# A change to a kernel

A Trainium2 kernel in Tile. Each change is traced through the code before it is run; then its result is given, and at the end why.

## The inputs

From the reference program:

~~~python
kernel_name = 'mk_adj_preln_d4_adj_64_1405c8'
~~~

The reference program's inputs, by name, type and shape:

~~~text
x: float32 [8, 2048, 64]
adj: float32 [2048, 2048]
L0_gnn_embedding: float32 [2048, 16]
L0_gnn_weight: float32 [16, 3, 64, 64]
L0_gnn_bias: float32 [16, 64]
L1_gnn_intervention_value: float32 [1, 64]
L1_gnn_W1: float32 [64, 128]
L1_gnn_b1: float32 [64]
L1_gnn_W2: float32 [64, 64]
L1_gnn_b2: float32 [64]
L2_gnn_w_nl: float32 [64, 2]
L2_gnn_b_nl: float32 [64]
L2_gnn_w_out: float32 [64, 64]
L2_gnn_b_out: float32 [64]
L3_gnn_a: float32 [128, 1]
~~~

## The kernel

This version passes the check below. Parts that the changes do not touch are left out, as marked.

~~~python
from contextlib import ExitStack, nullcontext
import concourse.bass as bass
import concourse.tile as tile
from concourse import mybir
from concourse.masks import make_identity
from concourse._compat import with_exitstack
F32 = mybir.dt.float32
F32R = mybir.dt.float32r
BF16 = mybir.dt.bfloat16
I32 = mybir.dt.int32
U8 = mybir.dt.uint8
U16 = mybir.dt.uint16
# ... lines 13 to 20 left out
def kernel_body(tc: tile.TileContext, *args):
    nc = tc.nc
    with tc.tile_pool(name="flagp", bufs=1) as flagp:
# ... lines 24 to 31 left out
        self._nc, self.on = tc.nc, ()
# ... lines 33 to 51 left out
def uniform_path(
# ... lines 53 to 68 left out
    b_out: bass.AP,
    a: bass.AP,
    out: bass.AP,
):
    nc = InOrder(tc)
    P = 128
    B, N, C = x.shape
    NP = B // 2
    NCH = N // P
    NB = N // 512
    D, K = weight.shape[0], weight.shape[1]
    DG = 512 // C
    G2 = 2 * NCH
    dram = ctx.enter_context(tc.tile_pool(name="dram", bufs=1, space=bass.MemoryType.DRAM))
    pro, prx = ExitStack(), ExitStack()
    psums = [pro.enter_context(tc.tile_pool(name="psump", bufs=1, space=bass.MemoryType.PSUM))]
    consts = ctx.enter_context(tc.tile_pool(name="consts", bufs=1))
    adjp = ctx.enter_context(tc.tile_pool(name="adjp", bufs=1))
    small = ctx.enter_context(tc.tile_pool(name="small", bufs=2))
# ... lines 88 to 94 stand in the diff
        return BT[:, m] if m < KEEP else BTs[m - KEEP]
    def btf(m):
        return BT.bitcast(F32)[:, m] if m < KEEP else BTs[m - KEEP].bitcast(F32)
    xs = [dram.tile([P, NCH, 2 * C], F32, name=f"xs{p}") for p in range(NP)]
    hs = [dram.tile([P, NCH, 2 * C], F32, name=f"hs{p}") for p in range(NP)]
    crowD = dram.tile([1, N], F32, name="crowD")
# ... lines 101 to 108 stand in the diff
    ] for layer in range(2)]
    def bank(tag, name):
        return psums[-1].tile([P, 512], F32, tag=tag, name=name)
    def keep_warm(tag, times):
        warm = bank(tag, "warm")
        for _ in range(times):
            nc.tensor.matmul(warm[:, :P], ones, ones, start=True, stop=True)
    def block(tag, name, bufs):
        return work.tile([P, 4, 2 * C], F32, tag=tag, name=name, bufs=bufs)
    ident = consts.tile([P, P], F32, name="ident")
    nc.gpsimd.memset(ident, 0.0)
    order = [nc.gpsimd.affine_select(
        out=ident, in_=ident, compare_op=ALU.not_equal, fill=1.0, base=0,
        pattern=[[-1, P]], channel_multiplier=1,
# ... lines 123 to 128 stand in the diff
        return slice(4 * nb, 4 * nb + 4)
    def rows_of(a, m):
        return a.rearrange("(b p t) n -> b t p n", p=P, t=4)[m // 4, m % 4]
# ... lines 132 to 137 left out
    def load_x(layer, p, nb, queue=nc.sync):
        acc = block("acc", f"acc_{layer}_{p}_{nb}", 2)
        fill_x(acc, layer, p, nb, queue)
        return acc
    def fill_x(acc, layer, p, nb, queue=nc.sync):
        if layer == 0:
            return queue.dma_start(runs(acc), runs_of(x, p, nb))
        return queue.dma_start(acc, xs[p][:, part(nb), :])
    def load_h(p, nb, name, pool):
        t = pool.tile([P, 4, 2 * C], F32, tag="hb", name=f"hb_{name}", bufs=hbufs[-1])
        nc.sync.dma_start(t, hs[p][:, part(nb), :])
        return t
# ... lines 150 to 162 left out
    def load_planes(layer, p, nb, pool):
        t = pool.tile([P, 512], F32, tag="hb", name=f"pt_{layer}_{p}_{nb}", bufs=hbufs[-1])
        pt = bits(t).rearrange("f (s n) -> f s n", s=2)
# ... lines 166 to 178 left out
    def load_crow(nb, name, tag="crow"):
        t = work.tile([P, 512], F32, tag=tag, name=f"crow_{name}", bufs=2)
        nc.sync.dma_start(t, crowD[:, nb * 512:(nb + 1) * 512].to_broadcast([P, 512]))
        return t
# ... lines 183 to 188 left out
    pending, later = [], []
    powers, firsts, variances, scales = [], [], [], []
    squares, lows, stored, products = [], [], [], []
    ahead = []
    def norm_stages(xt, name, done, out_):
        z = block("z", f"z_{name}", 3)
        g = groups(z)
        mean = small.tile([P, 8], F32, name="mean")
        nc.vector.tensor_reduce(each(mean), nodes(xt), axis=AX.X, op=ALU.add)
        for e in range(2):
            firsts.append(nc.vector.scalar_tensor_tensor(
                split(z)[:, :, e], each(mean)[:, :, e, None].to_broadcast([P, 4, C]), -1.0 / C,
                nodes(xt)[:, :, e], op0=ALU.mult, op1=ALU.add
            ))
        sq = block("sq", f"sq_{name}", 1)
        squares.append(nc.scalar.activation(sq, z, AF.Square))
        yield
        var = small.tile([P, 8], F32, name="var", bufs=3)
        nc.vector.tensor_reduce(var, groups(sq), axis=AX.X, op=ALU.add)
        variances.append(
            nc.vector.tensor_scalar(var, var, 1.0 / C, EPS, op0=ALU.mult, op1=ALU.add)
        )
        rstd = small.tile([P, 8], F32, name="rstd", bufs=3)
        powers.append(nc.gpsimd.tensor_tensor(rstd, var, mhalf, op=ALU.pow))
        yield
        h = z if out_ is None else out_
        scales.append(nc.vector.scalar_tensor_tensor(
            groups(h), g, 0.0, rstd[:, :, None].to_broadcast([P, 8, C]), op0=ALU.max, op1=ALU.mult
        ))
        done(h)
        yield
    def norm_relu(xt, name, done, out_=None):
        n = norm_stages(xt, name, done, out_)
        next(n)
        pending.append([n, 2])
    def go_on():
        with tc.issue_after(ahead.pop().ins) if ahead else nullcontext():
            for e in list(pending):
                next(e[0])
                e[1] -= 1
                if e[1] == 0:
                    pending.remove(e)
        if lastp:
            split_next()
        ahead.clear()
        if later:
            later.pop(0)()
    def all_done():
        while pending:
            go_on()
    copies, joined = [], []
    lastp = []
    hbufs = [2]
    def halves(src, name, pool=None, later=None):
        pool, bufs = (mids[-1], 6) if pool is None else (pool, 4)
        Hq = pool.tile([P, 4, 2 * C], F32R, tag="H", name=f"H_{name}", bufs=bufs)
        Lq = pool.tile([P, 4, 2 * C], F32R, tag="L", name=f"L_{name}", bufs=bufs)
        Hv, Lv = (split(a) if len(src.shape) == 4 else a for a in (Hq, Lq))
        copies.append(nc.scalar.copy(Hv, src))
        def rest():
            lows.append(nc.vector.tensor_tensor(Lv, src, Hv.bitcast(F32), op=ALU.subtract))
        rest() if later is None else later.append(rest)
        return Hq, Lq
    def scaled(ps, out, crow):
        crow, to = (a.rearrange("p (t q) -> p t q", t=4) for a in (crow, out))
# ... lines 254 to 258 left out
    def product(hl, nb, name, out, crow, fill={}, tag="mm"):
        ps = bank(tag, f"bv_{name}")
        chunks(ps, hl, nb, range(NCH), fill)
        return scaled(ps, out, crow)
    def chunks(ps, hl, nb, ms, fill={}):
        for m in ms:
            for i in range(2):
                nc.tensor.matmul(
                    ps, hl[m // 4][i][:, m % 4, :], bt(m)[:, nb * 512:(nb + 1) * 512],
                    start=(m == 0 and i == 0), stop=(m == NCH - 1 and i == 1),
                )
            if m in fill:
                fill[m]()
    def transposed(src, name):
        pt = psums[-1].tile([P, 4, P], F32, tag="tr", name=f"pt_{name}")
        for t in range(4):
            nc.tensor.transpose(pt[:, t, :], src(t), ident)
        return pt
    def to_feat(h, out, name):
        pt = transposed(lambda t: h[:, t, :], name)
        nc.scalar.copy(out, pt.rearrange("p t n -> p (t n)"))
# ... lines 280 to 282 left out
    def term(k, name):
        if k == 1:
            return l0t.tile([P, 512], F32, tag="t1", name=name, bufs=4)
        return l0f.tile([P, 512], F32, tag="tf", name=name, bufs=3)
    def t_rows(k, p, nb):
# ... lines 288 to 303 stand in the diff
    prox = prx.enter_context(tc.tile_pool(name="prox", bufs=1))
    emb = consts.tile([P, NCH, D], F32, name="emb")
    norm_order = tuple((p, nb) for nb in range(NB) for p in range(2))
    x01, x0s, loads = [], [], []
    def load_x01(queue):
        p, nb = norm_order[len(x01)]
        nm = f"x_{p}_{nb}"
        if p == 1:
            t = term(1, nm).rearrange("p (j f) -> p j f", j=4)
        else:
            t = block("acc" if nb < 2 else "crow", nm, 2)
# ... lines 315 to 318 left out
    cols = consts.tile([P, NCH, 1], F32, name="cols")
# ... lines 320 to 342 left out
    def sign(m):
        def half(hf):
            part_ = slice(hf * (N // 2), (hf + 1) * (N // 2))
            signs.append(nc.scalar.activation(bt(m)[:, part_], btf(m)[:, part_], AF.Sign))
        for hf in range(2):
            behind_a(lambda: half(hf), signs)
    crows = []
    def make_crow(nb):
        pg = transposed(lambda t: cols[:, 4 * nb + t, :].to_broadcast([P, P]), f"c_{nb}")
        tag = "crow" if nb < 2 else "acc"
        crow = work.tile([P, 512], F32, tag=tag, name=f"crow_{nb}", bufs=2)
# ... lines 354 to 399 left out
    def back(src, p, nb):
        pt = transposed(lambda t: src[:, t * P:(t + 1) * P], f"t1_{p}_{nb}")
        return halves(pt, f"t1_{p}_{nb}")
# ... lines 403 to 412 left out
    def stage(k, i):
        p, nb = norm_order[k]
# ... lines 415 to 422 left out
        if i == 1:
            behind_v(lambda: next(norms[k]))
        else:
            behind_a(lambda: behind_v(lambda: next(norms[k])), (squares, None, copies)[i])
# ... lines 427 to 434 left out
    def step(p, m, banks):
        for i in range(2):
            for nb, ps in enumerate(banks):
                last = nc.tensor.matmul(
                    ps, hls[p][m // 4][i][:, m % 4, :], bt(m)[:, nb * 512:(nb + 1) * 512],
                    start=(m == 0 and i == 0), stop=(m == NCH - 1 and i == 1),
# ... lines 441 to 447 stand in the diff
    pool_loads(order[0], (
        (row, 0), (row, 1), (xb, 2), (row, 2), (row, 3), (xb, 3), (row, 4),
# ... lines 450 to 455 left out
    behind_a(lambda: signs.append(nc.scalar.activation(
        bt(0)[:, :N // 2], btf(0)[:, :N // 2], AF.Sign
    )), signs)
    stage(0, 2)
    behind_v(lambda: signs.append(nc.vector.tensor_scalar(
        bt(0)[:, N // 2:], btf(0)[:, N // 2:], 0.0, None, op0=ALU.is_gt
# ... lines 462 to 508 left out
    t1T, hl1 = [], []
    for nb in range(NB):
# ... lines 511 to 518 left out
    for nb in range(3):
        to_TD(banks[1][nb], nb)
    nm = "0_1_3a"
    tx = work.tile([P, 512], F32, tag="z", name=f"t1T_{nm}", bufs=3)
    ps = bank("b1", f"bv_{nm}")
    for m in range(NCH):
        if m in (2, 7, 12):
            go_back(1 + m // 5)
        for i in range(2):
            nc.tensor.matmul(
                ps, hls[1][m // 4][i][:, m % 4, :], bt(m)[:, 3 * 512:],
                start=(m == 0 and i == 0), stop=(m == NCH - 1 and i == 1),
            )
    scaled(ps, tx, crows[3])
    store_t(1, 1, 3, tx)
    ahead.clear()
# ... lines 535 to 537 left out
    psums.append(tip.enter_context(tc.tile_pool(
        name="psumt", bufs=2, space=bass.MemoryType.PSUM, reuse_waits="tile"
    )))
# ... lines 541 to 547 stand in the diff
            t.rearrange("p (b c) -> p b c", b=2),
            bass.AP(tensor=src.tensor, offset=src.offset, ap=[[0, P], [0, 2], [1, C]]),
        )
    def col(src, width, name, t=None):
        t = consts.tile([P, width], F32, name=name) if t is None else t
        for hf in range(2):
            nc.sync.dma_start(t[hf * C:(hf + 1) * C, :], src)
        return t
    b2r = consts.tile([P, C], F32, name="b2r")
    nc.sync.dma_start(b2r, b2[None, :].to_broadcast([P, C]))
    b1c = consts.tile([P, 1], F32, name="b1c")
    b1s = consts.tile([P, 1], F32, name="b1s")
    def make_weights():
        col(b1[:, None], 1, "b1c", b1c)
        b2c = col(b2[:, None], 1, "b2c")
# ... lines 563 to 576 stand in the diff
        ps = psums[-1].tile([P, 4, P], F32, tag="tr", name="wP")
        b2b, bnb = b2c.to_broadcast([P, P]), bnl.to_broadcast([P, P])
# ... lines 579 to 594 stand in the diff
    w1e = consts.tile([P, P], F32, name="w1e")
    ivt = consts.tile([P, 1], F32, name="ivt")
    def feat(i, name):
        if i == 0:
            return term(1, name)
        return lastp[0].tile([P, 512], F32, tag="fm", name=name, bufs=4)
    two = (slice(0, C), slice(C, P))
    mapped = []
    def back_two(fTs, wmat, name):
        ps = psums[-1].tile([P, 2, 512], F32, tag="big", name=f"bn_{name}")
        for i, fT in enumerate(fTs):
            for t in range(4):
                for hf in range(2):
                    for bb in range(2):
                        at = t * P + hf * C
                        mapped.append(nc.tensor.matmul(
                            ps[two[hf], bb, (4 * i + t) * C:(4 * i + t + 1) * C],
                            fT[two[bb], at:at + C], wmat[two[bb], two[bb]],
# ... lines 613 to 616 left out
        ps = bank("mm", f"bn_{name}").rearrange("p (t f) -> p t f", t=4)
# ... lines 618 to 623 left out
    def begin_next(n, q):
# ... lines 625 to 627 left out
        nm = f"{layer}_{p}_{q}"
        hl, gT = ops.setdefault(n, ([], []))
# ... lines 630 to 632 left out
        pt = turned.pop(q) if q in turned else load_planes(1, p, q, lastp[0])
# ... lines 634 to 637 left out
    def first_operand(q):
        hl, gT = ops[0]
        hl.append(halves(back_whole(gT[q], w1e, f"u_{q}"), f"u_{q}"))
    def halve_two(n, q):
        if n < NP:
            hl, gT = ops[n]
            ps = back_two(gT[q:q + 2], w1e, f"u_{n}_{q}")
            for i in range(2):
                hl.append(halves(ps[:, 4 * i:4 * i + 4], f"u_{n}_{q + i}"))
    def rows4(r, times=4):
        return r.rearrange("p (b c) -> p b c", b=2)[:, None].to_broadcast([P, times, 2, C])
    def store_h(z, p, nb):
        nc.gpsimd.dma_start(hs[p][:, part(nb), :], z)
    def keep(p, nb, acc, name, more, store=store_h):
        norm_relu(acc, name, lambda z: store(z, p, nb))
        nc.gpsimd.tensor_tensor(nodes(acc), nodes(acc), more, op=ALU.add)
        kept.append(nc.gpsimd.dma_start(xs[p][:, part(nb), :], acc))
    t0s = []
    def restage(p, q):
        h = block("z", f"h_{p}_{q}", 3)
        nc.sync.dma_start(h, hs[p][:, part(q), :])
        t0s.append((h, p, q))
    def turn_t0():
        if t0s:
# ... lines 662 to 671 stand in the diff
    def make_emb(nb):
        if nb == 0:
            for hf in range(2):
                nc.vector.tensor_reduce(
# ... lines 676 to 737 stand in the diff
        bn = work.tile([P, 4, C], F32, tag="bn", name=f"bn_{p}_{nb}", bufs=1)
        nc.sync.dma_start(bn, biasD[:, part(nb), :])
        yt = block("z", f"yt_{p}_{nb}", 3)
# ... lines 741 to 746 left out
        x1s.append((p, nb, acc, yt, bn))
    def x1_add(to=None):
        p, nb, acc, yt, bn = x1s.pop(0)
        nc.vector.tensor_tensor(acc, acc, yt, op=ALU.add)
        nc.vector.tensor_tensor(
            nodes(acc), nodes(acc), bn[:, :, None, :].to_broadcast([P, 4, 2, C]), op=ALU.add
        )
# ... lines 754 to 830 stand in the diff
    psg = pgs.enter_context(tc.tile_pool(
        name="psumg", bufs=2, space=bass.MemoryType.PSUM, reuse_waits="tile"
    ))
    psl = pls.enter_context(tc.tile_pool(
        name="psuml", bufs=1, space=bass.MemoryType.PSUM, reuse_waits="tile"
# ... lines 836 to 842 stand in the diff
            for nb, ps in enumerate(lasts):
                multiply(
                    ps, hl[m // 4][i][:, m % 4, :], bt(m)[:, (nb + 1) * 512:(nb + 2) * 512],
                    start=(m == order_l[0] and i == 0), stop=(m == order_l[-1] and i == 1),
                )
    for m in order_l[:NCH - KEEP]:
        last_step(m)
    l0s.close()
    l0r.close()
# ... lines 852 to 868 stand in the diff
        for hf in range(2):
            nc.sync.dma_start(t2s[g % 2][two[hf]], TD[:, 2, :, cs].rearrange("b i n -> i b n"))
    gens, moved, pys = [], {}, []
    def gen_tile(g, i, h):
        pool = psg if not pys or len(gens) % 3 < 2 else psums[-1]
        tag = "gen" if pool is psg else "genx"
        gens.append(pool.tile([P, 2, 512], F32, tag=tag, name=f"gen_{g}_{i}_{h}"))
        return gens[-1]
# ... lines 877 to 905 stand in the diff
        store_t(2, 3, nb, t)
    ahead.clear()
    pls.close()
    hlp.close()
    mids.pop()
    hbufs.append(1)
# ... lines 912 to 915 left out
    typ = typs.enter_context(tc.tile_pool(name="typ", bufs=1, reuse_waits="tile"))
    pys.append(ExitStack())
    psums.append(pys[0].enter_context(tc.tile_pool(
        name="psumy", bufs=1, space=bass.MemoryType.PSUM, reuse_waits="tile"
    )))
# ... lines 921 to 957 stand in the diff
                yr = ys.rearrange("(x j) h u f -> j x h u f", j=4)
                yd = yD[nb][:, :, :, t].rearrange("t b (j h u) c -> j (t b) h u c", h=2, j=4)
                for j in range(4):
                    nc.gpsimd.dma_start(yd[j], yr[j][:, :, :, j * C:(j + 1) * C])
    def beside(g, at):
        if at == 0:
            split_next()
            go_on()
        elif x1s:
            x1_add()
        else:
            go_on()
        q = g // 4 - 1
        if g % 4 == 2 and q >= 0:
            if at == 0:
                turned[q] = load_planes(1, 0, q, typ)
            else:
                begin_next(0, q)
    def load_again(tag, count):
        t = wp.tile([P, count, N], F32R, tag=tag, name=f"BT_{tag}")
        for i in range(count):
            m = KEEP + len(BTs)
            BTs.append(t[:, i])
            nc.gpsimd.dma_start(bt(m), rows_of(MD, m))
    for g in range(NCH):
# ... lines 983 to 993 left out
            x1_load(0, g // 4)
        if g % 2 and g // 2 < KEEP:
# ... lines 996 to 1003 stand in the diff
    wps.close()
    l0.close()
    pys.pop().close()
    psums.pop()
    pgs.close()
    psums.append(ctx.enter_context(tc.tile_pool(
        name="psum", bufs=2, space=bass.MemoryType.PSUM, reuse_waits="tile"
    )))
    mids.append(ctx.enter_context(tc.tile_pool(name="hlq", bufs=1, reuse_waits="tile")))
    w1vT, w1eT, w2T, wos, w1v2, w1e2, r1e, rbo = (wl[:, i, :] for i in range(8))
# ... lines 1014 to 1019 stand in the diff
    while splits:
# ... lines 1021 to 1025 left out
    def test_load():
        if len(tested) == NCH * NB:
            return
        i, q = divmod(len(tested), NB)
        rows, part_ = slice(i * P, (i + 1) * P), slice(q * 512, (q + 1) * 512)
        st = lastp[0].tile([P, 512], F32, name="st", bufs=3)
        nc.sync.dma_start(st, adj[rows, part_])
        mt = lastp[0].tile([P, 512], BF16, name="mt", bufs=3)
        nc.sync.dma_start(mt, MD[part_, rows], transpose=True)
        tested.append((st, mt))
    def test(k):
        i, q = divmod(k, NB)
        st, mt = tested[k]
# ... lines 1039 to 1055 left out
    def step1(n, p, st, hl, gT):
        last = st == 2
        nm = f"1_{p}_{st}"
# ... lines 1059 to 1073 left out
        def finish_two(nb, ps):
            if not last:
                nc.vector.tensor_tensor(ps, ps, rows4(r1e, 8), op=ALU.add)
            for i in range(2):
                pn = ps[:, 4 * i:4 * i + 4]
# ... lines 1079 to 1108 left out
        fill = {}
        if st == 0:
            fill = {4: lambda: begin_next(n, 3)}
# ... lines 1112 to 1134 left out
        fill = {}
        if last and n + 1 < NP:
            fill = {5: lambda: begin_next(n + 1, 0), 11: lambda: begin_next(n + 1, 1)}
# ... lines 1138 to 1145 left out
        fill = {}
        if last and n + 1 < NP:
            fill = {6: lambda: begin_next(n + 1, 2), 9: lambda: halve_two(n + 1, 0)}
        elif last:
            fill = {
# ... lines 1151 to 1165 left out
    def first_step(hl, gT, crow_of, g_new, hl_new, nm, map_two, maps_two, finish_two, scale, add):
        two_ = [psums[-1].tile([P, 2, 512], F32, tag="big", name=f"bv2_{i}") for i in range(2)]
        sums = [two_[nb // 2][:, nb % 2] for nb in range(NB)]
        def crow(nb):
# ... lines 1170 to 1179 left out
        for nb in range(NB):
# ... lines 1181 to 1192 left out
        nc.on = ()
# ... lines 1194 to 1201 left out
    def layer1(n, p):
        hl, gT = ops[n]
        for st in range(3):
            hl, gT = step1(n, p, st, hl, gT)
# ... lines 1206 to 1212 left out
    def finish2(g, count=1):
        pn = back_two(es[g:g + count], wos, f"2_{g}")
# ... lines 1215 to 1229 left out
        p, nb = divmod(g, NB)
# ... lines 1231 to 1262 left out
        for nb in range(NB):
# ... lines 1264 to 1274 left out
        hl, _ = ops[n]
# ... lines 1276 to 1286 left out
        for nb in range(NB):
# ... lines 1288 to 1305 left out
            e = lastp[0].tile([P, 512], F32, tag="st", name=f"e_{nm}", bufs=3)
# ... lines 1307 to 1314 left out
    for _ in range(3):
# ... lines 1316 to 1341 left out
):
    nc = tc.nc
    P = 128
    B, N, C = x.shape
    NP = B // 2
    NCH = N // P
    NB = N // 512
    D, K = weight.shape[0], weight.shape[1]
    DG = 512 // C
    G2 = 2 * NCH
    consts = ctx.enter_context(tc.tile_pool(name="g_consts", bufs=1))
    adjp = ctx.enter_context(tc.tile_pool(name="g_adjp", bufs=1))
    work = ctx.enter_context(tc.tile_pool(name="g_work", bufs=2))
    small = ctx.enter_context(tc.tile_pool(name="g_small", bufs=2))
    dram = ctx.enter_context(tc.tile_pool(name="g_dram", bufs=1, space=bass.MemoryType.DRAM))
# ... lines 1357 to 1360 left out
        return work.tile([P, NCH, 2 * C], F32, tag="nm", name=name)
    def feat_tile(name):
        return work.tile([P, N], F32, tag="fm", name=name)
    def blk(tag, name, parts=P):
        return work.tile([parts, 512], F32, tag=tag, name=name)
    def bank(tag, name):
        return psum.tile([P, 512], F32, tag=tag, name=name)
# ... lines 1368 to 1373 left out
    def load_x(layer, p):
        xt = work.tile([P, NCH, 2 * C], F32, tag="x", name=f"x_{layer}_{p}")
        if layer == 0:
            for bb in range(2):
                nc.sync.dma_start(
                    xt[:, :, bb * C:(bb + 1) * C], x[2 * p + bb].rearrange("(j p) c -> p j c", p=P)
                )
        else:
            nc.sync.dma_start(xt, xs[p])
        return xt
# ... lines 1384 to 1395 left out
    def norm_relu(xt, name, pad=0):
        if pad:
            h = work.tile([P, NCH, 2, C + pad], F32, tag="nm", name=f"h_{name}")
            hg = h.rearrange("p j b c -> p (j b) c")[:, :, :C]
        else:
            h = node_tile(f"h_{name}")
            hg = groups(h)
        mean = small.tile([P, G2], F32, name="mean")
        nc.vector.tensor_reduce(mean, groups(xt), axis=AX.X, op=ALU.add)
        nc.vector.tensor_scalar(mean, mean, 1.0 / C, None, op0=ALU.mult)
        nc.vector.tensor_tensor(hg, groups(xt), spread(mean, C), op=ALU.subtract)
        var = small.tile([P, G2], F32, name="var")
        for q in range(4):
            sq = blk("blkb", f"sq_{name}_{q}")
            nc.scalar.activation(sq.rearrange("p (g c) -> p g c", c=C), hg[:, 8 * q:8 * q + 8, :], AF.Square)
            nc.vector.tensor_reduce(
                var[:, 8 * q:8 * q + 8], sq.rearrange("p (g c) -> p g c", c=C), axis=AX.X, op=ALU.add
            )
        nc.vector.tensor_scalar(var, var, 1.0 / C, EPS, op0=ALU.mult, op1=ALU.add)
        rstd = small.tile([P, G2], F32, name="rstd")
        nc.gpsimd.tensor_tensor(rstd, var, mhalf, op=ALU.pow)
        nc.vector.scalar_tensor_tensor(
            hg, hg, 0.0, spread(rstd, C), op0=ALU.max, op1=ALU.mult
        )
        return h
    def adj_mm(v, nb, name):
        ps = bank("mm", f"av_{name}_{nb}")
# ... lines 1423 to 1427 left out
        for nb in range(NB):
# ... lines 1429 to 1458 left out
        for hf in range(2):
# ... lines 1460 to 1480 left out
    def two_halves(src, width, name, pool=None):
        t = (pool or consts).tile([P, width], F32, name=name)
        for hf in range(2):
            nc.sync.dma_start(t[hf * C:(hf + 1) * C, :], src)
        return t
    def row(src, reps, name, pool=None):
# ... lines 1487 to 1489 left out
    def block_diag_T(src, name, pool=None):
        st = blk("blka", f"st_{name}", C)
        for hf in range(2):
            nc.sync.dma_start(st[:, hf * C:(hf + 1) * C], src)
        ps = bank("tr", f"ps_{name}")
# ... lines 1495 to 1497 left out
        for hf in range(2):
# ... lines 1499 to 1509 left out
        for hf in range(2):
# ... lines 1511 to 1517 left out
        ps = bank("tr", "ps_r1e")
# ... lines 1519 to 1524 left out
        ps = bank("tr", "ps_b1s")
# ... lines 1526 to 1529 left out
        ivt = consts.tile([1, 2 * C], F32, name="ivt")
        for hf in range(2):
# ... lines 1532 to 1545 left out
        nm = f"0_{p}"
        t1T = feat_tile(f"t1T_{p}")
        t1 = node_tile(f"t1_{p}")
        for nb in range(NB):
# ... lines 1550 to 1568 left out
        for nb in range(NB):
# ... lines 1570 to 1595 left out
        ps = psum.tile([P, 4, 2 * C], F32, tag="big", name=f"bn_{name}")
# ... lines 1597 to 1605 left out
        steps = 3
# ... lines 1607 to 1609 left out
        for nb in range(NB):
# ... lines 1611 to 1645 left out
        for nb in range(NB):
# ... lines 1647 to 1655 left out
        for nb in range(NB):
# ... lines 1657 to 1680 left out
        S = l3p.tile([P, 2], F32, name="S", bufs=1)
# ... lines 1682 to 1687 left out
        E = l3p.tile([P, NCH, 2], F32, name="E")
# ... lines 1689 to 1692 left out
        nc.scalar.activation(E, s2, AF.Exp, bias=qe_col)
# ... lines 1694 to 1699 left out
        nc.vector.tensor_tensor(hg, hg, spread(Ef, C), op=ALU.mult)
# ... lines 1701 to 1769 left out
    nxt = {}
    nxt["x"] = x_next
    nxt["h"] = norm_relu(x_next, "0_0")
    for n in range(4 * NP):
# ... lines 1774 to 1777 left out
        if layer == 3 and p == 0:
            l3p = l3.enter_context(tc.tile_pool(name="g_l3p", bufs=2))
            ones = l3p.tile([P, P], F32, name="ones", bufs=1)
# ... lines 1781 to 1784 left out
        xt, h, sc = nxt["x"], nxt["h"], nxt.get("sc")
# ... lines 1786 to 1816 left out
    arrays, args = {}, []
# ... lines 1818 to 1821 left out
    for i, (shape, dtype) in enumerate(_OUTS):
# ... lines 1823 to 1829 left out
~~~

## The check

Each version is built for the chip and then run in the instruction-level simulator with its race detector on. The run must end, and the outputs must be finite and agree with the reference within bounds. A version can fail by a data race, a semaphore race, a deadlock, NaN or inf, wrong values, a read of memory that it has not written, or a refusal by the build. The simulator fills memory that was never written with NaN and refuses most reads of bytes that still belong to an earlier tile. Tile gives a tile its slot at its first write; tiles of one tag take their slots in the order in which the code first writes them, while other ready work may be reordered; a deadlock over slots is found when the kernel is built.

## Change 1, to the kernel above

~~~diff
--- before.py
+++ after.py
@@ -88,7 +88,7 @@
     work = ctx.enter_context(tc.tile_pool(name="work", bufs=2))
     rights, mids = [ExitStack()], []
     adjh = rights[0].enter_context(tc.tile_pool(name="adjh", bufs=1, side="right"))
-    KEEP = 4
+    KEEP = 3
     BT = adjp.tile([P, KEEP, N], F32R, name="BT")
     BTs = [adjh.tile([P, N], F32R, name=f"BT_{m}") for m in range(KEEP, NCH)]
     def bt(m):
@@ -101,8 +101,8 @@
     biasD = dram.tile([P, NCH, C], F32, name="biasD")
     TD = dram.tile([B, K, C, N], F32, name="TD")
     yD = [dram.tile([4, B, 32, 4, C], F32, name=f"yD{nb}") for nb in range(NB)]
-    embD = dram.tile([P, NCH, P + C], F32, name="embD")
-    wgD = dram.tile([P, D, 2 * P], F32, name="wgD")
+    embD = dram.tile([P, NCH, P], F32, name="embD")
+    wgD = dram.tile([2 * D, 4, K * D * C], F32, name="wgD")
     MD = dram.tile([N, N], BF16, name="MD")
     hp = [[
         dram.tile([NB, 2, P, 512], U16, name=f"hp{layer}_{p}") for p in range(NP)
@@ -123,6 +123,8 @@
     )]
     ones = consts.tile([P, P], F32, name="ones")
     nc.vector.memset(ones, 1.0)
+    onesr = bt(NCH - 1)[:, :P]
+    nc.vector.tensor_copy(onesr, ones)
     mhalf = consts.tile([P, 8], F32, name="mhalf")
     nc.gpsimd.memset(mhalf, -0.5)
     def part(nb):
@@ -288,16 +290,12 @@
         return TD[2 * p:2 * p + 2, k, :, nb * 512:(nb + 1) * 512]
     def store_t(k, p, nb, t):
         (nc.gpsimd if k else nc.scalar).dma_start(t_rows(k, p, nb), t)
-    def norm_0(p, nb, also=None, xt=None):
+    def norm_0(p, nb, also, xt):
         def done(z):
-            if also is not None:
-                also(z)
-            stored.append(
-                (nc.gpsimd if xt is None else nc.scalar).dma_start(hs[p][:, part(nb), :], z)
-            )
-        if xt is not None:
-            return norm_stages(xt, f"0_{p}_{nb}", done, None)
-        norm_relu(x0s.pop(0), f"0_{p}_{nb}", done)
+            also(z)
+            if p < 2:
+                stored.append(nc.scalar.dma_start(hs[p][:, part(nb), :], z))
+        return norm_stages(xt, f"0_{p}_{nb}", done, None)
     hlp = ExitStack()
     mids.append(hlp.enter_context(tc.tile_pool(name="hlp", bufs=1)))
     chain, kept = [], []
@@ -441,7 +439,20 @@
                 )
         return last
     banks = [[bank(f"b{4 * p + nb}", f"bv_{p}_{nb}a") for nb in range(4 - p)] for p in range(2)]
-    keep_warm("tr", 34)
+    keep_warm("tr", 14)
+    side = [bank(f"b{i}", f"side_{i}") for i in range(4)]
+    def beside_ones(rows, width, times):
+        for i in range(times):
+            r = i % (P // rows)
+            nc.tensor.matmul(
+                side[r][:, :width], onesr[rows * r:rows * r + rows],
+                onesr[rows * r:rows * r + rows, :width], start=True, stop=True,
+            )
+    beside_ones(64, P, 32)
+    beside_ones(P, P, 8)
+    beside_ones(64, C, 16)
+    beside_ones(32, P, 16)
+    keep_warm("tr", 8)
     for _ in range(2):
         load_x01(nc.sync)
     row, dia, xb = load_adj, load_dg, lambda k: load_x01(nc.gpsimd)
@@ -541,7 +552,6 @@
     l0s, l0r = ExitStack(), ExitStack()
     l0f = l0s.enter_context(tc.tile_pool(name="l0f", bufs=1))
     l0q = l0r.enter_context(tc.tile_pool(name="l0q", bufs=1, side="right"))
-    wgs = l0q.tile([P, D, 2 * P], F32, name="wgs")
     wD = dram.tile([P, 8, P], F32, name="wD")
     def fill_row(t, src):
         nc.sync.dma_start(
@@ -563,14 +573,16 @@
         bnl = col(b_nl[:, None], 1, "bnl")
         wn = col(w_nl, 2, "wnl")
         ws = consts.tile([P, 1], F32, name="wsum")
-        raw = block("z", "wz0", 3)
+        raw, tr = (block("acc", f"wz{i}", 2) for i in range(2))
         nc.gpsimd.memset(raw, 0.0)
+        row = work.tile([P, P], F32, tag="bn", name="row_o", bufs=1)
+        fill_row(row, b_out)
+        col(iv.rearrange("o c -> c o"), 1, "ivt", ivt)
         for i, w in enumerate((w1[:, :C], w1[:, C:], w2, w_out)):
             for hf in range(2):
                 hs_ = slice(hf * C, (hf + 1) * C)
                 nc.sync.dma_start(raw[hs_, i, hs_], w)
         yield
-        tr, pr = (block("z", f"wz{i}", 3) for i in (1, 2))
         nc.vector.tensor_copy(tr, transposed(lambda t: raw[:, t, :], "wT"))
         nc.vector.tensor_copy(w1e, tr[:, 1])
         yield
@@ -579,16 +591,15 @@
         pairs = ((raw[:, 2], tr[:, 0]), (raw[:, 2], tr[:, 1]), (b2b, tr[:, 1]), (bnb, tr[:, 3]))
         for i, (lhsT, rhs) in enumerate(pairs):
             nc.tensor.matmul(ps[:, i, :], lhsT, rhs, start=True, stop=True)
+        pr = term(0, "wz2").rearrange("p (i n) -> p i n", i=4)
         nc.vector.tensor_copy(pr, ps)
         p1 = bank("tr", "wb1s")
         nc.tensor.matmul(p1[:, :1], tr[:, 0], b2c, start=True, stop=True)
         nc.vector.tensor_tensor(b1s, p1[:, :1], b1c, op=ALU.add)
-        fill_row(raw[:, 0, :], b_out)
-        nc.vector.tensor_tensor(pr[:, 3, :], pr[:, 3, :], raw[:, 0, :], op=ALU.add)
+        nc.vector.tensor_tensor(pr[:, 3, :], pr[:, 3, :], row, op=ALU.add)
         nc.vector.tensor_scalar(wn, wn, INV_SQRT2, None, op0=ALU.mult)
         nc.vector.tensor_tensor(ws, wn[:, 0:1], wn[:, 1:2], op=ALU.add)
         nc.vector.tensor_scalar(tr[:, 3, :], tr[:, 3, :], ws, None, op0=ALU.mult)
-        col(iv.rearrange("o c -> c o"), 1, "ivt", ivt)
         nc.gpsimd.dma_start(wD[:, 0:4], tr)
         nc.gpsimd.dma_start(wD[:, 4:8], pr)
         yield
@@ -662,10 +673,10 @@
             h, p, nb = t0s.pop(0)
             t0T = to_feat(h, term(0, f"t0T_{p}_{nb}"), f"t0_{p}_{nb}")
             store_t(0, p, nb, t0T)
-    rows_ = [consts.tile([P, 1], F32, name=f"rows_{hf}") for hf in range(2)]
+    rows_ = [consts.tile([P, 1], F32, name=f"rows_{hf}") for hf in range(3)]
     e4s = []
     def repeat_emb(nb):
-        e4 = block("z", f"e4_{nb}", 3).rearrange("p t (r d) -> p t r d", r=8)
+        e4 = block("sq", f"e4_{nb}", 1).rearrange("p t (r d) -> p t r d", r=8)
         for r in range(8):
             nc.gpsimd.tensor_copy(e4[:, :, r], emb[:, part(nb), :])
         e4s.append(e4)
@@ -676,62 +687,65 @@
                     rows_[hf], ident.rearrange("p (r h d) -> p h r d", h=2, d=D)[:, hf],
                     axis=AX.XY, op=ALU.add,
                 )
+            nc.vector.tensor_tensor(rows_[2], rows_[0], rows_[1], op=ALU.subtract)
         e4 = e4s.pop(0)
-        et = term(0, f"et_{nb}").rearrange("p (t n) -> p t n", t=4)
         pt = transposed(lambda t: e4[:, t].rearrange("p r d -> p (r d)"), f"e_{nb}")
-        nc.scalar.copy(et, pt)
-        nc.scalar.dma_start(embD[:, part(nb), :P], et)
-        e2 = term(0, f"e2_{nb}")[:, :4 * C].rearrange("p (t j n) -> p (t j) n", t=4, j=4)
-        ev = et.rearrange("p t (j h n) -> p h (t j) n", j=4, h=2)
-        nc.vector.tensor_scalar(e2, ev[:, 0], rows_[0], None, op0=ALU.mult)
-        nc.vector.scalar_tensor_tensor(e2, ev[:, 1], rows_[1], e2, op0=ALU.mult, op1=ALU.add)
-        nc.gpsimd.dma_start(embD[:, part(nb), P:], e2.rearrange("p (t j) n -> p t (j n)", t=4))
+        eh = l0f.tile([P, 512], F32R, tag="tf", name=f"eh_{nb}", bufs=3)
+        el = term(0, f"el_{nb}")
+        parts(el, eh, pt.rearrange("p t n -> p (t n)"))
+        nc.gpsimd.dma_start(embD[:, part(nb), :], el.rearrange("p (t n) -> p t n", t=4))
+    def parts(out, high, src):
+        nc.scalar.copy(high, src)
+        nc.vector.tensor_scalar(out, src, rows_[1], None, op0=ALU.mult)
+        nc.vector.scalar_tensor_tensor(
+            out, high.bitcast(F32), rows_[2], out, op0=ALU.mult, op1=ALU.add
+        )
     def make_wg():
-        wr = []
+        wr = {}
         for k, tag in ((2, "acc"), (0, "acc"), (1, "sq")):
-            wr.append(work.tile([P, 512], F32, tag=tag, name=f"wr_{k}", bufs=1 + (tag == "acc")))
+            wr[k] = work.tile([P, 512], F32, tag=tag, name=f"wr_{k}", bufs=1 + (tag == "acc"))
             nc.sync.dma_start(
-                wr[-1], weight[:, k].rearrange("d (g i) o -> d g (i o)", g=8)
+                wr[k], weight[:, k].rearrange("d (g i) o -> d g (i o)", g=8)
             )
         pick = work.tile([P, 8, 2, D], F32, tag="bn", name="pick", bufs=1)
         for up in range(2):
             nc.vector.tensor_copy(pick[:, :, up], ident.rearrange("p (d g) -> p g d", g=8))
         yield
-        for k, t in zip((2, 0, 1), wr):
+        nc.vector.tensor_tensor(wr[0], wr[0], wr[2], op=ALU.subtract)
+        nc.vector.tensor_scalar(wr[2], wr[2], 2.0, None, op0=ALU.mult)
+        for k in (2, 0, 1):
             ps = psums[-1].tile([P, 2, 512], F32, tag="wt", name=f"wt_{k}")
-            rows = t.rearrange("p (i o) -> p i o", i=8)
+            if k == 2:
+                rows = wr[k].rearrange("p (i u r o) -> p r i u o", u=2, r=4, o=8)
+            else:
+                rows = wr[k].rearrange("p (i r o) -> p r i o", r=4, o=D)
             for g in range(8):
                 for r in range(4):
                     nc.tensor.matmul(
                         ps[32 * r:32 * r + 32, g // 4, (g % 4) * P:(g % 4 + 1) * P],
-                        pick[:, g].rearrange("p u d -> p (u d)"), rows[:, :, D * r:D * r + D],
+                        pick[:, g].rearrange("p u d -> p (u d)"), rows[:, r],
                         start=(g % 4 == 0), stop=(g % 4 == 3),
                     )
-            pv = ps.rearrange("p a f -> p (a f)").rearrange("p (q o) -> p o q", o=D)
-            to = [wgs[:, :, q * C:(q + 1) * C] for q in range(4)]
+            pv = ps.rearrange("p a f -> p (a f)")
+            if k != 1:
+                st = l0q.tile([P, D, 1 + (k < 2), C], F32, tag=f"wst{k}", name=f"wst_{k}")
+            hq = l0q.tile([P, D, C], F32R, tag="whq", name=f"whq_{k}")
             if k == 2:
-                for q, hf in ((2, 0), (3, 1)):
-                    nc.vector.tensor_scalar(
-                        to[q], pv, rows_[hf], 2.0, op0=ALU.mult, op1=ALU.mult
+                for u in range(2):
+                    parts(
+                        st.rearrange("p (j u) z i -> p u j (z i)", u=2)[:, u],
+                        hq.rearrange("p (j u) i -> p u j i", u=2)[:, u],
+                        pv.rearrange("p (i u j) -> p u j i", u=2, j=8)[:, u],
                     )
             else:
-                nc.vector.tensor_scalar(to[k], pv, rows_[0], None, op0=ALU.mult)
-            if k == 0:
-                nc.vector.scalar_tensor_tensor(
-                    to[0], to[2], -0.5, to[0], op0=ALU.mult, op1=ALU.add
-                )
+                parts(st[:, :, k], hq, pv.rearrange("p (i o) -> p o i", o=D))
+            if k:
+                f0 = (k - 1) * 2 * D * C
+                for r in range(4):
+                    sv = st[32 * r:32 * r + 32].rearrange("p o k i -> p (o k i)")
+                    nc.sync.dma_start(wgD[:, r, f0:f0 + sv.shape[1]], sv)
             yield
-        nc.gpsimd.dma_start(wgD, wgs)
-        yield
     wg_steps = make_wg()
-    def source(kind, p, q):
-        if kind == "b":
-            t = l0q.tile([P, 512], F32, tag="hb", name=f"t1b_{q}", bufs=hbufs[-1])
-            nc.sync.dma_start(t, t_rows(1, p, q))
-            return lambda: back(t, p, q)
-        h = load_h(p, q, f"0_{p}_{q}", l0q)
-        t0s.append((h, p, q))
-        return lambda: halves(h, f"0_{p}_{q}")
     x1s = []
     def x1_load(p, nb):
         acc = load_x(0, p, nb)
@@ -754,77 +768,86 @@
         keep(p, nb, acc, f"1_{p}_{nb}", b2r[:, None, None].to_broadcast([P, 4, 2, C]),
              lambda z, p, nb: to(z) if to else splits.append(lambda: store_planes(z, 1, p, nb)))
     steps = make_weights()
-    rounds = [("b", 0), ("b", 1), ("a", 2), ("b", 2), ("a", 3), ("b", 3)]
-    hl, rows_c, t1T_0 = hl1, [], t1T
+    rounds = [("b", 0), ("a", 2), ("b", 1), ("b", 2), ("a", 3), ("b", 3)]
+    crows_t = crows[:2] + [l0q.tile([P, 512], F32, name=f"cr_{nb}") for nb in (2, 3)]
+    for nb in (2, 3):
+        nc.gpsimd.tensor_copy(crows_t[nb], crows[nb])
+    hl_of = {("b", 0): hl1, **{key: [] for key in rounds[1:]}}
+    zs_t, t1b, t1_of, acts = {}, {}, {}, {}
+    def at(i, m, f, *args):
+        acts.setdefault((i, m), []).append(lambda: f(*args))
     def load_ahead(i):
-        rows_c.append(load_crow(i % 4, f"0_{i}"))
-        if i < 8:
-            x0s.append(load_x(0, 2 + i // 4, i % 4))
-        if i // 4 in (2, 4):
-            restage(i // 8 - 1, i % 4)
+        b, q = divmod(i, 4)
+        if b in (0, 3):
+            x0s.append(load_x(0, 2 if b == 0 else 3, q))
+        elif b == 1:
+            t1b[q] = work.tile([P, 512], F32, tag="z", name=f"t1b_{q}", bufs=3)
+            nc.sync.dma_start(t1b[q], t_rows(1, 1, q))
+        if b in (2, 4):
+            restage(b // 2 - 1, q)
+    def half(p, q):
+        z = zs_t[p, q]
+        hl_of["a", p].append(halves(z, f"0_{p}_{q}"))
+        t0s.append((z, p, q))
+    def turn(p, q):
+        hl_of["b", p].append(back(t1b[q] if p == 1 else t1_of[p, q], p, q))
+    def store_chunk(m):
+        nc.gpsimd.dma_start(rows_of(MD, m), btf(m))
+    for p, b in ((2, 0), (3, 12)):
+        for q, (i, m) in enumerate(((b + 1, 5), (b + 2, 5), (b + 3, 9), (b + 4, 2))):
+            at(i, m, half, p, q)
+    for p, places in (
+        (1, ((5, 8), (6, 8), (7, 5), (7, 10))), (2, ((9, 8), (10, 8), (11, 5), (11, 10))),
+        (3, ((17, 8), (18, 8), (19, 8), (20, 4))),
+    ):
+        for q, place in enumerate(places):
+            at(*place, turn, p, q)
+    for i in (1, 2, 3, 4, 8, 9, 10, 11, 13, 14, 15, 16, 17, 18, 19, 20):
+        at(i, 12, turn_t0)
+    at(16, 14, turn_t0)
+    for q in range(NB):
+        at(3 + q, NCH, repeat_emb, q)
+        at(4 + q, 6 if q == 0 else 3, make_emb, q)
+        at(q, NCH, store_t, 1, 0, q, t1T[q])
+    at(4, -1, next, steps)
+    at(6, 6, next, steps)
+    at(6, 13, next, steps)
+    at(8, -1, next, wg_steps)
+    for i, m in ((9, 4), (10, 4), (11, 2)):
+        at(i, m, next, wg_steps)
+    for k, m in enumerate(range(KEEP, NCH)):
+        at(5 + k, NCH, store_chunk, m)
+    def act(i, m):
+        for f in acts.pop((i, m), ()):
+            f()
     load_ahead(0)
     nc.on = ("tensor", "vector", "scalar", "gpsimd", "sync")
     for n, (kind, p) in enumerate(rounds):
-        after = rounds[n + 1] if n + 1 < len(rounds) else None
         own = kind == "a"
-        nxt, srcs, t1T = [], {}, []
-        for nb in range(NB if after else 1):
+        for nb in range(NB if n + 1 < len(rounds) else 1):
             i = 4 * n + nb
             nm = f"0_{p}_{nb}{kind}"
-            crow = rows_c.pop(0)
-            waiting = len(t0s)
-            load_ahead(i + 1)
-            if after and not own:
-                srcs[nb] = source(*after, nb)
-            if i < 8:
-                norm_0(2 + i // 4, nb)
-            if i < 4:
-                repeat_emb(i)
-            elif i == 8:
-                next(wg_steps)
-            elif i == 12:
-                next(steps)
-            fill = {}
-            if 0 < i < 5:
-                fill[4] = lambda i=i: make_emb(i - 1)
-            elif i == 14:
-                fill[3] = fill[14] = lambda: next(steps)
-            elif 9 <= i < 12:
-                fill[4] = lambda: next(wg_steps)
-            def make(q, src):
-                return lambda: nxt.append(src[q]())
-            def turn(q, tiles, p):
-                return lambda: nxt.append(back(tiles[q], p, q))
-            if own and nb > 0:
-                fill[8] = turn(nb - 1, t1T, p)
-            elif after and not own:
-                if nb in (1, 2):
-                    fill[8] = make(nb - 1, srcs)
-                elif nb == 3:
-                    fill[6] = make(2, srcs)
-                    fill[10] = make(3, srcs)
-            if kind == "b" and nb == 0 and n and rounds[n - 1][0] == "a":
-                fill[4] = late
-            if waiting:
-                fill[12] = turn_t0
-            t = product(hl, nb, nm, term(1 if own else 2, f"t{2 - own}T_{nm}"), crow, fill=fill)
+            fill = {m: (lambda m=m: act(i, m)) for j, m in list(acts) if j == i and 0 <= m < NCH}
+            if n in (0, 3):
+                pn = 2 if n == 0 else 3
+                norm = norm_0(pn, nb, lambda z, key=(pn, nb): zs_t.update({key: z}), x0s.pop(0))
+                next(norm)
+                for m in (3, 7):
+                    fill[m] = lambda f=fill.get(m, lambda: None): (next(norm), f())
+            if i < 20:
+                load_ahead(i + 1)
+            act(i, -1)
+            t = product(
+                hl_of[kind, p], nb, nm, term(1 if own else 2, f"t{2 - own}T_{nm}"), crows_t[nb],
+                fill=fill,
+            )
             store_t(1 if own else 2, p, nb, t)
             if own:
-                t1T.append(t)
-            if i == 12:
-                next(wg_steps)
-            go_on()
-            go_on()
-            if i < NB:
-                store_t(1, 0, i, t1T_0[i])
-            elif 8 <= i < 8 + NCH - KEEP:
-                nc.gpsimd.dma_start(rows_of(MD, i - 8 + KEEP), btf(i - 8 + KEEP))
-        if own:
-            def late(nxt=nxt, t1T=t1T, p=p):
-                nxt.append(back(t1T[3], p, 3))
-        if after:
-            hl = nxt
-    all_done()
+                t1_of[p, nb] = t
+            act(i, NCH)
+    assert not acts and not t0s and not pending
+    hl = hl_of["b", 3]
+    ahead.clear()
     tip.close()
     psums.pop()
     pgs, pls = ExitStack(), ExitStack()
@@ -836,7 +859,7 @@
     ))
     multiply = nc.tensor.matmul
     lasts = [psl.tile([P, 512], F32, tag=f"l{nb}", name=f"bv_3_{nb}c") for nb in range(1, NB)]
-    crow_l = rows_c + [load_crow(2, "l_2"), load_crow(3, "l_3", "acc")]
+    crow_l = [crows_t[1], load_crow(2, "l_2"), load_crow(3, "l_3", "acc")]
     order_l = tuple(range(KEEP, NCH)) + tuple(range(KEEP))
     def last_step(m):
         for i in range(2):
@@ -852,17 +875,22 @@
     rights.pop().close()
     wps = ExitStack()
     wp = ctx.enter_context(tc.tile_pool(name="wp", bufs=1, side="right", reuse_waits="tile"))
-    wg = wp.tile([P, D, 2 * P], F32, tag="A", name="wg")
+    wg = wp.tile([P, 2, K * D * C], F32R, tag="A", name="wg")
     w1s = [wp.tile([P, P, C], F32, tag="BC"[i], name=f"w1_{i}") for i in range(2)]
-    w2 = wp.tile([P, C, C], F32, tag="D", name="w2")
-    nc.sync.dma_start(wg, wgD)
+    w2 = wp.tile([P, P, C // 2], F32, tag="D", name="w2")
     typ0 = wps.enter_context(tc.tile_pool(name="typ0", bufs=1, side="right", reuse_waits="tile"))
     tts = [typ0.tile([P, B, P], F32, name="tt_0")]
     t2s = [typ0.tile([P, B, P], F32, name="t2_0")]
     es_ = {}
     def load_e(g):
-        es_[g] = typ0.tile([P, P + C], F32, tag="E", name=f"E_{g}", bufs=2)
-        nc.sync.dma_start(es_[g], embD[:, g])
+        es_[g] = typ0.tile([P, P], F32R, tag="E", name=f"E_{g}", bufs=3)
+        nc.gpsimd.dma_start(es_[g], embD[:, g])
+    def load_wg():
+        for i in range(8):
+            rho, c = divmod(i, 4)
+            nc.gpsimd.dma_start(
+                wg[D * i:D * i + D], wgD[D * (c // 2):D * (c // 2) + D, 2 * rho:2 * rho + 2]
+            )
     def load_group(g):
         cs = slice(g * P, (g + 1) * P)
         nc.sync.dma_start(tts[g % 2], TD[:, :2, :, cs].rearrange("b k i n -> (k i) b n"))
@@ -877,29 +905,30 @@
     def make_w(g, i):
         e = es_[g]
         ps = [gen_tile(g, i, h) for h in range(2)]
-        if i < 4:
-            w, per, at = w1s[g % 2], 4, 4 * i
-            wide, row, cols_ = P, e[:, :P], slice(0, P)
-        else:
-            w, per, at = w2, 8, 8 * (i - 4)
-            wide, row, cols_ = C, e[:, P:], slice(P, 2 * P)
-        for o in range(per):
-            for r in range(4):
-                rs = slice(32 * r, 32 * r + 32)
+        k2 = i > 3
+        n0 = 8 * (i - 4 if k2 else i)
+        for o in range(8):
+            q, n = divmod(n0 + o, D // 2 if k2 else D)
+            at = 2 * D * C * k2 + n * P
+            for r in range(2):
+                rs = two[r]
                 multiply(
-                    ps[r // 2][:, r % 2, o * wide:(o + 1) * wide],
-                    wg[rs, at + o, cols_], row[rs, :], start=True, stop=True,
+                    ps[r].rearrange("p a f -> p (a f)")[:, o * P:(o + 1) * P],
+                    wg[rs, q, at:at + P], e[rs, :], start=True, stop=True,
                 )
+        w, per = (w2, D) if k2 else (w1s[g % 2], 2 * D)
         for h in range(2):
-            to = w.rearrange("p n (r o) -> p r n o", r=4)[:, 2 * h:2 * h + 2, :, at:at + per]
-            src = ps[h].rearrange("p r (o n) -> p r n o", o=per)
-            moved[h] = (nc.vector.tensor_copy, nc.scalar.copy)[h](to, src)
+            src = ps[h].rearrange("p a f -> p (a f)").rearrange("p (o n) -> p n o", o=8)
+            moved[h] = (nc.vector.tensor_copy, nc.scalar.copy)[h](
+                w[:, :, per * h + n0:per * h + n0 + 8], src
+            )
     load_e(0)
     load_e(1)
+    load_wg()
     load_group(0)
     for k, m in enumerate(order_l[NCH - KEEP:]):
         last_step(m)
-        for i in ((0, 1), (2, 3), (4,), (5,))[k]:
+        for i in ((0, 1), (2, 3), (4, 5))[k]:
             make_w(0, i)
     for nb in range(1, NB):
         t = scaled(lasts[nb - 1], term(1, f"t2T_0_3_{nb}c"), crow_l[nb - 1])
@@ -921,37 +950,49 @@
     tts.append(typ.tile([P, B, P], F32, name="tt_1"))
     t2s.append(typ.tile([P, B, P], F32, name="t2_1"))
     yps, yss = {}, {}
-    def apply_k(g, u, k, hfs=(0, 1)):
+    def apply_k(g, u, k):
         T, s_ = divmod(u, 2)
         yp, tt, t2 = yps[g, T], tts[g % 2], t2s[g % 2]
         wa = w1s[g % 2].rearrange("p (j q) o -> p q j o", j=4)
-        wb = w2.rearrange("p (j n) o -> p n j o", j=4)
-        for hf, t in ((hf, t) for hf in hfs for t in range(4)):
-            n_ = 8 * T + 4 * s_ + t
-            q_ = D * hf + n_
-            lhsT, rhs = ((tt, wa[:, q_]), (t2[two[hf]], wb[two[hf], n_]))[k]
+        wb = w2.rearrange("p (j q) o -> p q j o", j=4)
+        def one(hf, t, par, lhsT, rhs, start, stop):
+            q_ = D * hf + 8 * T + 4 * s_ + t
+            at = (2 * hf + s_) * P
             multiply(
-                yp[32 * t:32 * t + 32, hf, s_ * 4 * C:(s_ + 1) * 4 * C],
-                lhsT.rearrange("p b (j q) -> p (b j) q", j=4)[:, :, q_], rhs,
-                start=(k == 1 and s_ == 0), stop=(k == 0 and s_ == 1),
+                yp[32 * t:32 * t + 32, par, at:at + P],
+                lhsT.rearrange("p b (j q) -> p (b j) q", j=4)[:, :, q_], rhs[:, q_],
+                start=start, stop=stop,
             )
+        for hf in range(2):
+            if k == 0:
+                for par in range(2):
+                    for t in range(4):
+                        one(hf, t, par, tt, wa[:, :, :, 32 * par:32 * par + 32], False,
+                            hf == 1 and s_ == 1)
+                continue
+            for t in range(4):
+                for par in range(2):
+                    one(hf, t, par, t2[two[par]], wb[two[par]], hf == 0 and s_ == 0, False)
     def apply_w(g, i):
         T = i // 3
         if i in (0, 3):
             yps[g, T] = psums[-1].tile([P, 2, 512], F32, tag="yb", name=f"yb_{g}_{T}")
         u = 2 * T
-        if i == 3 * T:
+        if i % 3 == 0:
             apply_k(g, u, 1)
             apply_k(g, u + 1, 1)
         else:
             apply_k(g, u + i % 3 - 1, 0)
         if i in (2, 5):
             if T == 0:
-                yss[g] = typ.tile([P, 2, 4, 4 * C], F32, tag="ys", name=f"ys_{g}", bufs=2)
+                yss[g] = typ0.tile([P, 2, 4, 4 * C], F32, tag="ys", name=f"ys_{g}", bufs=2)
             ys, yp = yss[g], yps[g, T]
-            for hf in range(2):
-                (nc.scalar.copy, nc.vector.tensor_copy)[hf](
-                    ys[:, hf, 2 * T:2 * T + 2, :].rearrange("p s f -> p (s f)"), yp[:, hf]
+            for par in range(2):
+                (nc.scalar.copy, nc.vector.tensor_copy)[par](
+                    ys[:, :, 2 * T:2 * T + 2, :].rearrange(
+                        "p h s (j r o) -> p h (s j) r o", j=4, r=2
+                    )[:, :, :, par],
+                    yp[:, par].rearrange("p (h x o) -> p h x o", h=2, o=32),
                 )
             if T == 1:
                 nb, t = divmod(g, 4)
@@ -996,8 +1037,7 @@
             nc.gpsimd.dma_start(rows_of(MD, g // 2), btf(g // 2))
         if g == NCH - 2:
             BTs.clear()
-            load_again("A", 2)
-            load_again("B", 4)
+            load_again("A", 3)
     nc.on = ("tensor", "gpsimd")
     typs.close()
     hbufs.append(2)
@@ -1014,6 +1054,7 @@
     lastp.append(ctx.enter_context(tc.tile_pool(name="lastp", bufs=1)))
     last_z = []
     x1_add(last_z.append)
+    load_again("B", 4)
     load_again("C", 4)
     load_again("D", 2)
     all_done()
~~~

### Trace

1. The hunks, in order.
- `KEEP` 4 to 3: `BT` holds 3 chunks, `BTs` 13.
- `embD` becomes [128,16,128], `wgD` [2D,4,K·D·C].
- New `onesr = bt(NCH - 1)[:, :P]`, written by a Vector copy.
- `norm_0` drops the `hs` store for p ≥ 2.
- Warm-up: `side` tiles on PSUM tags b0 to b3, row-tiled matmuls.
- `wgs` removed; `make_weights` moves to tags acc, bn, tf.
- `rows_[2]`, `e4` on tag sq, new `parts`; `make_wg` writes `wgD` through `st`, `hq`.
- Round loop rewritten around `acts`; `crows_t`; `crow_l`.
- `wg` F32R [128,2,K·D·C], `w2` [128,128,32], `load_wg`, new `make_w`, `apply_k`, `ys` in `typ0`.
- `load_again("A", 3)`, B moved later.

2. Sizes. From `ident.rearrange("p (r h d)", h=2, d=D)` with four 32-row strips, D=16; K=3, C=64, N=2048, NCH=16, B=8, NP=4.

3. `onesr`. `bt(15)` is `BTs[12]`; the copy writes columns 0:128 before the warm-up reads them. The later adjacency load of chunk 15 writes the same tile, so Tile orders it after those matmuls. The copy's output is F32R, as `Hq` already is for a compute write.

4. Do the `side` tiles deadlock with `banks`? Pool `psump` has bufs=1. `banks[0]` uses b0 to b3, created before `side`, but slots come at first write. `side` is written in `beside_ones`, before any `step`, has no reader, and frees after its last matmul. `banks` then take the slots.

5. Row tiles in the warm-up. `beside_ones(64, P, 32)`: r alternates 0,1, rows 0:64 into `side[0]`, rows 64:128 into `side[1]`. `beside_ones(P, P, 8)`: all into `side[0]`, full array. `beside_ones(64, C, 16)`: as the first. `beside_ones(32, P, 16)`: r = 0..3, rows 32r into `side[r]`. Within a call each row tile has its own bank. Across calls: rows 64:128 last write `side[1]` at i=15 of the third call; the fourth call's second matmul writes `side[1]` from rows 32:64. Can these two be in the bank together? The Trainium skill, "PSUM — Partial Sum Buffer", records the collision for different row tiles of one tiling mode; these are a 64-row and a 32-row mode, and it does not say what a mode change orders. This remains possible, not shown.

6. Slot cycles in the rounds (i = 4n+nb, last i=20). Tag z, 3 slots, by first write: z(2,0..3) at i=0..3, freed after `half` and `turn_t0`. `half(2,0)` at (1,5), turned (1,12); (2,1) at (2,5),(2,12); (2,2) at (3,9),(3,12); (2,3) at (4,2),(4,12). `t1b[0]` loads at the start of i=3 while z(2,2), z(2,3) live: three. `t1b[1]` at i=4 start: z(2,3), `t1b[0]`, itself. `t1b[2]` at i=5 start: three t1b. `t1b[3]` at i=6 start follows the release of `t1b[0]` at (5,8). `restage(0,0)` at i=7 start: `t1b[2]`, `t1b[3]` live, `t1b[1]` freed at (6,8). Three again.

7. Middle. restage (0,1..3) at i=8,9,10 starts, turned at (8..11,12), two live. z(3,0) i=12, z(3,1) i=13, z(3,0) turned (13,12). i=15: z(3,3) written first, z(3,2) live, restage(1,0): three; (15,12) pops z(3,2). i=16 start: z(3,3), h(1,0), h(1,1). `t0s` order is h(1,0), h(1,1), z(3,3) (appended at (16,2)); pops (16,12),(16,14),(17,12),(18,12),(19,12) empty the list with h(1,2), h(1,3). At i=17 start z(3,3), h(1,2); at i=18 h(1,2), h(1,3). The assert holds; `acts` keys up to (20,12) and chunk stores (5..17) are all reached.

8. H/L, 6 slots. Readers need `hl[m//4]` appended before m: (a,2) quarter 3 at (4,2), needed m=12; (b,3) quarter 3 at (20,4). During a round four operands are live until its last block. Round 0: `hl1` plus (2,0),(2,1) make six; (2,2) at (3,9) follows release of `hl1[0]` after m=3. (7,5) and (7,10) follow m=3 and m=7. (19,8) likewise. (4,2): live (2,0..2), `hl1` done. No cycle.

9. Tags acc, sq, bn, tf. acc (2): x loads to i=2 start; `raw` at i=4, `tr` at (6,6), both done at (6,13); `wr_2`, `wr_0` at i=8, done (10,4); x(3,0) at i=11. sq (1): `e4_0` after i=3, read (4,6); each later `e4` follows the previous read; `e4_3` read (7,3); `wr_1` i=8 to (11,2); next `sq` i=12. bn: `row` read at (6,13), `pick` at i=8. tf: `eh`, `el`, `pr` release through their own DMAs. `crows[2]`,`crows[3]` on acc are copied out before `load_ahead(0)`; `crows[0:2]` keep tag crow, and `load_crow(2)` takes the slot `crows[0]` frees after i=20.

10. Generator counts. `make_weights` has three yields, called at (4,-1),(6,6),(6,13). `make_wg` has four, called four times. `rows_[2]` is written in `make_emb(0)` at (4,6), before `parts` in `make_wg`.

11. `parts` arithmetic. h=0 rows: rows_1=0, rows_2=1, out=high. h=1 rows: out=src−high. `embD` and `wgD` carry high on d-rows 0:16, low on 16:32. `load_wg`: block i, rho=i//4, c=i%4, takes weight half c//2; `e` on the same partitions alternates high, low by c%2. Over 64 rows the sum is (Wh+Wl)(eh+el). Scalar and Vector both read `pt` in one PSUM tensor; Tile serialises them.

12. `wgD` coverage. k=2: f0=2048, width 1024. k=0 fills `st[:,:,0]` without store; k=1 reuses that `st`, f0=0, width 2048. All 3072 written.

13. Channel mapping, i<4: n0=8i, q=(n0+o)//16, output channel 16(2rho+q)+n = 32h+n0+o, the column written to `w1s`. k2: q=(n0+o)//8, n in 0..7, 128 columns are (u,i) with j=n; `rows` gives o=32u+8r+j, r=2h+q, so column 16h+8q+j in `w2`, partition half u holds channels 32u+. `apply_k` k=1 uses `wb[two[par]]` into bank `par`, k=0 uses columns 32par; `ys` copy places r=par. Consistent. Row tiles r=0,1 go to separate `ps` tiles; par goes to separate banks.

14. PSUM flags in `apply_k`. Per quadrant t and bank par, the first write is k=1, s_=0, hf=0 with start; columns (2hf+s_)·128 are disjoint, later k=1 writes overwrite cleared bits, k=0 adds. Full-array k=0 writes follow 64-row writes into the same bank, as the order k=1 then k=0 intends.

15. Reload counts: 3+4+4+2=13 matches 16−3. Tag A is 24 KiB both as `wg` and three chunks; D stays 16 KiB. `ys` moves 8 KiB between pools; the total cannot be formed. `load_e` with a casting DMA sits on GpSimd, the legal queue. Other readers of `hs[2]`, `hs[3]` are in left-out lines; `source` was the printed one and is removed.

16. Weighing. No certain fault appears. The open risks are the cross-mode writes into `side[1]`, SBUF space, and F32R row-tiled operands. The riskiest new access is `side[r]`, kept apart per call by `r = i % (P // rows)`. A pass is the likelier outcome, a bank conflict next.

Verdict before the run: it passes the check (chance of passing: 57 in 100).

### Result

The version passed the check.

## Why change 1 passed

A near version failed with a data race:

~~~text
PsumBankConflict: PSUM bank conflict (core 0): PE WRITE(yb_0_0_2635) and the earlier PE WRITE(yb_0_0_2635) both use PSUM bank 5, partitions 0-31, and nothing orders them: the earlier instruction is PE instruction #1501 and engine PE is only synchronized with PE instructions through #1483. PSUM collision: two Tensor Engine matmuls from different row tiles (stationary operands at SBUF partitions 64 and 0, tiling mode 64x32) write the same PSUM bank quadrant (partitions 0-31 and 0-31) without ordering. The PE array runs different row tiles of one tiling mode concurrently; on trn2 this is NRT error 1004 (PSUM_COLLISION) at 4 or more fp32 columns per matmul and silently wrong sums at 1-2 columns. [cut]
~~~

From that version to this one (the hunks that bear on the fault; one other is left out):

~~~diff
--- before.py
+++ after.py
@@ -956,22 +956,22 @@
         wa = w1s[g % 2].rearrange("p (j q) o -> p q j o", j=4)
         wb = w2.rearrange("p (j q) o -> p q j o", j=4)
-        def one(hf, t, lhsT, rhs, cs, start, stop):
+        def one(hf, t, par, lhsT, rhs, start, stop):
             q_ = D * hf + 8 * T + 4 * s_ + t
-            out = yp[32 * t:32 * t + 32, hf, s_ * 4 * C:(s_ + 1) * 4 * C]
+            at = (2 * hf + s_) * P
             multiply(
-                out.rearrange("p (j o) -> p j o", j=4)[:, :, cs],
+                yp[32 * t:32 * t + 32, par, at:at + P],
                 lhsT.rearrange("p b (j q) -> p (b j) q", j=4)[:, :, q_], rhs[:, q_],
                 start=start, stop=stop,
             )
-        if k == 0:
-            for hf in range(2):
-                for t in range(4):
-                    one(hf, t, tt, wa, slice(0, C), False, s_ == 1)
-            return
-        for first in range(2):
+        for hf in range(2):
+            if k == 0:
+                for par in range(2):
+                    for t in range(4):
+                        one(hf, t, par, tt, wa[:, :, :, 32 * par:32 * par + 32], False,
+                            hf == 1 and s_ == 1)
+                continue
             for t in range(4):
                 for par in range(2):
-                    cs = slice(32 * par, 32 * par + 32)
-                    one(par ^ first, t, t2[two[par]], wb[two[par]], cs, not first and s_ == 0, False)
+                    one(hf, t, par, t2[two[par]], wb[two[par]], hf == 0 and s_ == 0, False)
     def apply_w(g, i):
         T = i // 3
@@ -988,7 +988,10 @@
                 yss[g] = typ0.tile([P, 2, 4, 4 * C], F32, tag="ys", name=f"ys_{g}", bufs=2)
             ys, yp = yss[g], yps[g, T]
-            for hf in range(2):
-                (nc.scalar.copy, nc.vector.tensor_copy)[hf](
-                    ys[:, hf, 2 * T:2 * T + 2, :].rearrange("p s f -> p (s f)"), yp[:, hf]
+            for par in range(2):
+                (nc.scalar.copy, nc.vector.tensor_copy)[par](
+                    ys[:, :, 2 * T:2 * T + 2, :].rearrange(
+                        "p h s (j r o) -> p h (s j) r o", j=4, r=2
+                    )[:, :, :, par],
+                    yp[:, par].rearrange("p (h x o) -> p h x o", h=2, o=32),
                 )
             if T == 1:
~~~

The weak place is the k=1 pass of `apply_k`. The new `w2` holds output channels 32·par onward on partition half `par`, so 64-row tiles from partitions 0 and 64 both feed `yp`. The rule comes from the Trainium skill, "PSUM — Partial Sum Buffer", and the message agrees with it: different row tiles of one tiling mode must not write one bank quadrant unordered.

The near version chose the bank by `hf` and called `one(par ^ first, t, t2[two[par]], ...)`. With t=0, first=0 and par=0, rows 0:64 write half 0. With first=1 and par=1, rows 64:128 write half 0 again, on partitions 0-31. Half 1 has the mirror pair, which comes first in the code: rows 64:128 at first=0, par=1, then rows 0:64 at first=1, par=0. The mirror pair on half 1 fits the message on `yb_0_0_2635`, with operands "at SBUF partitions 64 and 0" in mode 64x32; the PSUM bank 5 that it names is half 1 of that two-bank tile.

This version writes `yp[32 * t:32 * t + 32, par, at:at + P]`. The bank index equals the row tile, and `hf` moves into the column through `at = (2 * hf + s_) * P`. The `ys` copy reads `yp[:, par]` to match. The earlier kernel was protected the same way, pairing bank `hf` with `t2[two[hf]]`.

The 128-row k=0 matmuls still follow 64-row writes into the same banks. The simulator accepted this; on the chip it is not run.

The trace in hindsight. Step 13 decided it: "par goes to separate banks". Step 16 ranked `side[r]` riskier instead.

Step 7 is false in "(15,12) pops z(3,2)": h(1,0) was queued first and is popped. The live tiles at the start of i=16 are z(3,2), z(3,3), h(1,1), and the queue is z(3,2), h(1,1), z(3,3), not "h(1,0), h(1,1), z(3,3)". Three slots still suffice.

Step 9 is false for `eh` in "release through their own DMAs": no DMA reads `eh`, and its slot frees after the last Vector read in `parts`. Step 15's "`ys` moves 8 KiB" is false: `bufs=2` makes 16 KiB.

Steps 3 and 15 rested on left-out lines; step 2 inferred sizes. The pass settles SBUF space, the F32R row-tiled operands and the cross-mode writes into `side[1]`, for the build and simulator only.

To carry over. When a weight layout changes which partition half feeds a row-tiled matmul, list for each PSUM bank and quadrant the start partitions of the stationary operands that write it. Within one tiling mode, unordered writes to it must all come from one row tile.
